# A change to a kernel

A Trainium2 kernel in raw Bass. Each change is traced through the code before it is run; then its result is given, and at the end why.

## The inputs

From the reference program:

~~~python
kernel_name = 'mk_recurrent_d2_jaxref_r8_63f2a5'
~~~

The reference program's inputs, by name, type and shape:

~~~text
L0_attn_x: float32 [2, 1024, 512]
L0_attn_Wq: float32 [512, 16, 32]
L0_attn_bq: float32 [16, 32]
L0_attn_Wk: float32 [512, 16, 8]
L0_attn_bk: float32 [16, 8]
L0_attn_Wv: float32 [512, 16, 8]
L0_attn_bv: float32 [16, 8]
L0_ffn_gate_w: float32 [513, 3]
L0_ffn_gate_b: float32 [3]
L0_ffn_w1: float32 [3, 512, 512]
L0_ffn_b1: float32 [3, 512]
L0_ffn_w2: float32 [3, 512, 512]
L0_ffn_b2: float32 [3, 512]
L1_attn_Wq: float32 [512, 512]
L1_attn_Wk: float32 [128, 512]
L1_attn_Wv: float32 [128, 512]
L1_attn_Wo: float32 [512, 512]
L1_ffn_qweight_gu: uint32 [64, 2752]
L1_ffn_qzeros_gu: uint32 [4, 344]
L1_ffn_scales_gu: float32 [4, 2752]
L1_ffn_g_idx_gu: int32 [512]
L1_ffn_qweight_down: uint32 [172, 512]
L1_ffn_qzeros_down: uint32 [10, 64]
L1_ffn_scales_down: float32 [10, 512]
L1_ffn_g_idx_down: int32 [1376]
~~~

## The kernel

This version passes the check below. Parts that the changes do not touch are left out, as marked.

~~~python
from contextlib import ExitStack
import concourse.bass as bass
from concourse import mybir
F32 = mybir.dt.float32
F32R = mybir.dt.float32r
U32 = mybir.dt.uint32
I32 = mybir.dt.int32
ALU = mybir.AluOpType
ACT = mybir.ActivationFunctionType
AX = mybir.AxisListType
P = 128
B, T, E = 2, 1024, 512
TOKENS = B * T
TILES = TOKENS // P
CH = 512
CHUNKS = TOKENS // CH
TPC = CH // P
KT = E // P
D, H, HKV = 16, 32, 8
G = H // HKV
EXPERTS = 3
EPS = 1e-5
QKV = 3 * D * HKV + EXPERTS + 1
NB = D * HKV
VISION = int(T * 0.3)
def flat(ap):
    return ap.rearrange("p a b -> p (a b)")
def three(pe, out, wh, wl, mh, ml, first, last):
    pe.matmul(out, wh, ml, start=first, stop=False)
    pe.matmul(out, wl, mh, start=False, stop=False)
    return pe.matmul(out, wh, mh, start=False, stop=last)
def layer0(nc, x, Wq, bq, Wk, bk, Wv, bv, gate_w, gate_b, w1, b1, w2, b2, ident_d, strength_d, x1_d):
    with ExitStack() as ctx:
        def sb(name, shape, dt=F32):
            return ctx.enter_context(nc.sbuf_tensor(name, shape, dt))
        def sem(name):
            return ctx.enter_context(nc.semaphore(name))
        SL, UB, WB, AB = 2, 3, 3, 3
        NF = SL * KT
        BT = TILES // B
        QB = 3 * NB
        BR = 32 + EXPERTS
        w1h, w1l = sb("w1h", [P, SL, KT, E], F32R), sb("w1l", [P, SL, KT, E], F32R)
        w2h, w2l = sb("w2h", [P, SL, KT, E], F32R), sb("w2l", [P, SL, KT, E], F32R)
        wst = sb("wst", [P, WB, KT, E])
        w3h, w3l = sb("w3h", [P, KT, QKV], F32R), sb("w3l", [P, KT, QKV], F32R)
        b2r = sb("b2r", [BR, E], F32R)
        b2on = sb("b2on", [BR, B, SL, P], F32R)
        b1_sb, b1m = sb("b1_sb", [P, EXPERTS, KT]), sb("b1m", [P, B, SL, 2, KT])
        ident, ones = sb("ident", [P, P]), sb("ones", [P, P])
        mean_var, stats = sb("mean_var", [P, TILES, 2]), sb("stats", [P, TILES, 6])
        nmean, rstd, nmr = sb("nmean", [P, TILES]), sb("rstd", [P, TILES]), sb("nmr", [P, TILES])
        neg_half, veps = sb("neg_half", [P, TILES]), sb("veps", [P, TILES])
        abs_sum, strength, weighed = sb("abs_sum", [P, TILES]), sb("strength", [P, 2, TILES]), sb("weighed", [P, 2, TILES])
        bias_row = sb("bias_row", [P, B, QKV])
        lrow = sb("lrow", [1, B, 3 * EXPERTS])
        means, ratio = sb("means", [P, 2]), sb("ratio", [P, 1])
        logits0, ge, rank = sb("logits0", [P, EXPERTS]), sb("ge", [P, EXPERTS]), sb("rank", [P, EXPERTS])
        sel = sb("sel", [P, 2, EXPERTS])
        msk, oh = sb("msk", [P, B, SL, 2]), sb("oh", [P, B, SL, EXPERTS])
        idx = sb("idx", [1, B, SL], I32)
        prods, sel_slot = sb("prods", [P, 2, SL, EXPERTS]), sb("sel_slot", [P, B, 2, SL])
        em, emo, msel = sb("em", [BR, EXPERTS]), sb("emo", [BR, SL, EXPERTS]), sb("msel", [BR, SL])
        xb = sb("xb", [P, UB, TPC, E])
        xn = sb("xn", [P, 2, E])
        xth, xtl = sb("xth", [P, KT, CH], F32R), sb("xtl", [P, KT, CH], F32R)
        t0 = sb("t0", [P, 2, CH])
        ah, al = sb("ah", [P, AB, CH], F32R), sb("al", [P, AB, CH], F32R)
        qkv = sb("qkv", [P, TPC, QKV])
        moe = sb("moe", [P, TPC, E])
        pa, pb = sb("pa", [P, D, D, HKV]), sb("pb", [P, D, HKV, D])
        sc, at = sb("sc", [P, D, D]), sb("at", [P, D, D])
        so = sb("so", [P, D, HKV])
        s_sb = sb("s_sb", [P, TPC, D, HKV])
        gl, gexp = sb("gl", [P, TPC, EXPERTS]), sb("gexp", [P, TPC, EXPERTS])
        gt = sb("gt", [P, 6, TPC])
        coef, coef2 = sb("coef", [P, TPC, SL]), sb("coef2", [P, TPC, SL])
        bank = ctx.enter_context(nc.psum_tensor("bank", [P, 8, 512], F32))
        smax = bank[:, 1, 0:D]
        rsum = bank[:, 1, D:3 * D].rearrange("p (u d) -> p u d", u=2)
        b2f = t0[0:BR, 0]
        qst, w3f = wst[:, WB - 1], flat(wst[:, 1])[:, 0:KT * QKV].rearrange("p (k q) -> p k q", k=KT)
        pa_row = pa[:, :, :, :].rearrange("p a b c -> p (a b c)")
        gwr, junk = pa_row[0:1, 0:E * EXPERTS], pa_row[0:1, E * EXPERTS:(E + 1) * EXPERTS + E - EXPERTS]
        magnitude = pb[:, :, :, :].rearrange("p a b c -> p (a b c)").rearrange("p (t e) -> p t e", t=TPC)
        qkv_row = flat(qkv[:, :, :])
        brow, bqr = qkv_row[0:1, 0:QB], qkv_row[0:1, QB:QB + E]
        x0n = s_sb[:, :, :, :].rearrange("p a b c -> p (a b c)")[0:1, :]
        xin = [sem(f"xin{u}") for u in range(UB)]
# ... lines 90 to 96 stand in the diff
        weighed_done, ratio_ps, routed, masked = (sem(n) for n in ("weighed_done", "ratio_ps", "routed", "masked"))
        hi_done, w1_ready, w2_ready = sem("hi_done"), sem("w1_ready"), sem("w2_ready")
        xn_ready, tp_ready, xth_ready, xtl_ready = sem("xn_ready"), sem("tp_ready"), sem("xth_ready"), sem("xtl_ready")
        qkv_ps, qkv_ready = sem("qkv_ps"), sem("qkv_ready")
        p1_done, redA, sc_ready, exp_done, p2_done, redB = (sem(n) for n in ("p1_done", "redA", "sc_ready", "exp_done", "p2_done", "redB"))
        gl_ready, gexp_ready, coef_ready = sem("gl_ready"), sem("gexp_ready"), sem("coef_ready")
        f1_ps, act_ready, sum_ready, split_ready = (sem(n) for n in ("f1_ps", "act_ready", "sum_ready", "split_ready"))
        f2_step, moe_first, moe_ready = sem("f2_step"), sem("moe_first"), sem("moe_ready")
        gate_ready, x1_ready = sem("gate_ready"), sem("x1_ready")
        x1v = x1_d.rearrange("(c t p) e -> p c t e", p=P, t=TPC)
        xv = x.rearrange("b (c t p) e -> p (b c) t e", p=P, t=TPC)
        def piece(c):
            return (xb[:, 0], xb[:, 1], xb[:, 2], moe[:, :, :])[c]
        def piece_in(c):
            return (xin[0], xin[1], xin[2], x3_in)[c]
        def turn_bank(t):
            return bank[:, (0, 2, 0, 3)[t]]
        def project_bank(t):
            return bank[:, (0, 2, 3, 0)[t]]
        def router_bank(b):
            return bank[:, (5, 0)[b]]
        block = ctx.enter_context(nc.Block())
        @block.sync
        def _(sp):
            for c in range(2):
                sp.dma_start(xb[:, c], xv[:, c]).then_inc(xin[c], 16)
            sp.dma_start(qst, Wq.rearrange("(k p) d h -> p k (d h)", p=P)).then_inc(qkv_in, 16)
            sp.dma_start(w3f[:, :, NB:2 * NB], Wk.rearrange("(k p) d h -> p k (d h)", p=P)).then_inc(qkv_in, 16)
            sp.dma_start(w3f[:, :, 2 * NB:3 * NB], Wv.rearrange("(k p) d h -> p k (d h)", p=P)).then_inc(qkv_in, 16)
# ... lines 126 to 131 stand in the diff
            sp.wait_ge(routed, 1)
            first = [sp.value_load(idx[0:1, 0, s:s + 1], min_val=0, max_val=EXPERTS - 1) for s in range(SL)]
            weights(0, first[0])
            sp.wait_ge(w3_lo, 1)
            weights(1, first[0])
            weights(2, first[1])
            sp.wait_ge(w1_ready, 1)
            weights(3, first[1])
            sp.wait_ge(routed, 2)
            second = [sp.value_load(idx[0:1, 1, s:s + 1], min_val=0, max_val=EXPERTS - 1) for s in range(SL)]
            sp.wait_ge(w2_ready, 1)
            weights(4, second[0])
            sp.wait_ge(w1_ready, 2)
            weights(5, second[0])
            sp.wait_ge(w2_ready, 2)
            weights(6, second[1])
            for c in range(CHUNKS):
                u = c % UB
                sp.wait_ge(x1_ready, (c + 1) * TPC)
                sp.dma_start(x1v[:, c], xb[:, u]).then_inc(xout[u], 16)
                if c == 0:
                    sp.wait_ge(xout[0], 16)
                    sp.dma_start(xb[:, 0], xv[:, UB]).then_inc(xin[0], 16)
                    sp.wait_ge(w1_ready, 3)
                    weights(7, second[1])
            sp.wait_ge(xout[0], 32)
            sp.wait_ge(xout[1], 16)
            sp.wait_ge(xout[2], 16)
        @block.gpsimd
        def _(pool):
            pool.memset(ones[:, :], 1.0)
            pool.memset(neg_half[:, :], -0.5)
            pool.memset(w3f[:, :, QKV - 1:QKV], 0.0)
            pool.memset(bias_row[:, :, QKV - 1:QKV], 0.0)
            pool.memset(oh[:, :, :, :], 0.0)
            pool.drain().then_inc(consts, 1)
            def scales(c):
                tiles = slice(c * TPC, c * TPC + TPC)
                pool.wait_ge(mean_done, c + 1)
                pool.tensor_scalar(veps[:, tiles], mean_var[:, tiles, 1], EPS, None, ALU.add)
                pool.drain()
                pool.tensor_tensor(rstd[:, tiles], veps[:, tiles], neg_half[:, tiles], ALU.pow)
                pool.drain()
                pool.tensor_tensor(nmr[:, tiles], nmean[:, tiles], rstd[:, tiles], ALU.mult).then_inc(rstd_done, 1)
            def low_part_w2(n):
                pool.wait_ge(hi_done, n + 1)
                s = n % 4 // 2
                pool.tensor_tensor(w2l[:, s], wst[:, n % WB], w2h[:, s].bitcast(F32), ALU.subtract).then_inc(w2_ready, 1)
            def scores(c, t):
                i = c * TPC + t
                pool.wait_ge(qkv_ready, i + 1)
                if i > 0:
                    pool.wait_ge(redA, i)
                q = qkv[:, t, 0:NB].rearrange("p (d o h) -> p d o h", o=1, h=HKV).broadcast_to([P, D, D, HKV])
                k = qkv[:, t, NB:2 * NB].rearrange("p (o e h) -> p o e h", o=1, h=HKV).broadcast_to([P, D, D, HKV])
                pool.tensor_tensor(pa[:, :, :, :], q, k, ALU.mult).then_inc(p1_done, 1)
            def mix(c, t):
                i = c * TPC + t
                pool.wait_ge(exp_done, i + 1)
                if i > 0:
                    pool.wait_ge(redB, i)
                a = at[:, :, :].rearrange("p d (o e) -> p d o e", o=1).broadcast_to([P, D, HKV, D])
                v = qkv[:, t, 2 * NB:3 * NB].rearrange("p (o e h) -> p o h e", o=1, h=HKV).broadcast_to([P, D, HKV, D])
                pool.tensor_tensor(pb[:, :, :, :], a, v, ALU.mult).then_inc(p2_done, 1)
            scales(0)
            scales(1)
            pool.wait_ge(w3_hi, 1)
            pool.tensor_tensor(w3l[:, :, :], w3f, w3h[:, :, :].bitcast(F32), ALU.subtract).then_inc(w3_lo, 1)
            scales(2)
            pool.wait_ge(lrow_ready, B)
            pool.wait_ge(w1_ready, 1)
            scores(0, 0)
            low_part_w2(1)
            scales(3)
            pool.wait_ge(abs_done, 3 * TPC)
            for c in range(CHUNKS):
                if c > 0:
                    scores(c, 0)
                for t in range(TPC):
                    if t + 1 < TPC:
                        scores(c, t + 1)
                    mix(c, t)
                    if t == 0 and c % 2 == 0:
                        low_part_w2(4 * (c // 2) + 3)
                if c == 1:
                    low_part_w2(5)
        @block.scalar
        def _(act):
            act.dma_start(ident[:, :], ident_d).then_inc(ident_in, 16)
            act.dma_start(gwr, gate_w[0:E].rearrange("(o a) e -> o (a e)", o=1)).then_inc(row_in, 16)
            act.dma_start(bqr, bq.rearrange("(o d) h -> o (d h)", o=1)).then_inc(row_in, 16)
            act.dma_start(brow[:, NB:2 * NB], bk.rearrange("(o d) h -> o (d h)", o=1)).then_inc(row_in, 16)
            act.dma_start(brow[:, 2 * NB:3 * NB], bv.rearrange("(o d) h -> o (d h)", o=1)).then_inc(row_in, 16)
# ... lines 225 to 231 stand in the diff
                act.wait_ge(piece_in(c), 16)
                act.wait_ge(mean_done, c + 1)
                for t in range(TPC):
                    k = c * TPC + t
                    if c < 2 and t % 2 == 0:
                        act.drain()
                    to = (bank[:, 6 + t % 2], bank[:, 6 + t % 2], magnitude[:, t], moe[:, t])[c]
                    act.activation(to, piece(c)[:, t], ACT.Abs, bias=nmean[:, k:k + 1],
                                   accum_out=abs_sum[:, k:k + 1]).then_inc(abs_done, 1)
            def first_token(b):
                k = b * BT
                act.wait_ge(rstd_done, 2 * b + 1)
                if b > 0:
                    act.wait_ge(lrow_ready, b)
                act.activation(x0n, piece(2 * b)[0:1, 0], ACT.Identity, bias=nmr[0:1, k:k + 1],
                               scale=rstd[0:1, k:k + 1]).then_inc(x0_ready, 1)
            def normalize(c, t):
                k = c * TPC + t
                if t == 0:
                    act.wait_ge(xin[c % UB], 16 * (c // UB + 1))
                    act.wait_ge(rstd_done, c + 1)
                if k >= 2:
                    act.wait_ge(tp_ready, k - 1)
                act.activation(xn[:, t % 2], xb[:, c % UB, t], ACT.Identity, bias=nmr[:, k:k + 1],
                               scale=rstd[:, k:k + 1]).then_inc(xn_ready, 1)
            def high_part_x(c, t):
                if c > 0 and t == 0:
                    act.wait_ge(f1_ps, c * NF)
                act.wait_ge(tp_ready, c * TPC + t + 1)
                act.activation(xth[:, :, t * P:t * P + P], turn_bank(t).rearrange("p (k q) -> p k q", k=KT),
                               ACT.Copy).then_inc(xth_ready, 1)
            def high_part_w(n):
                s = n % 4 // 2
                act.wait_ge(w_in[n % WB], 16 * (n // WB + 1))
                if n >= 4:
                    last = NF + s * KT + KT
                    act.wait_ge((f1_ps, f2_step)[n % 2], last)
                act.activation((w1h, w2h)[n % 2][:, s], wst[:, n % WB], ACT.Copy).then_inc(hi_done, 1)
            def functions(c, m):
                g, b, s, n = c * NF + m, c // 2, m // KT, m % KT
                act.wait_ge(f1_ps, g + 1)
                if g >= 2:
                    act.wait_ge(sum_ready, g - 1)
                for i, f in enumerate((ACT.Tanh, (ACT.Silu, ACT.Gelu)[s])):
                    to = (t0[:, m % 2], bank[:, 2 + m % 2])[i]
                    mm = act.activation(to, bank[:, 2 + m % 2], f, bias=b1m[:, b, s, i, n:n + 1], scale=msk[:, b, s, i:i + 1])
                mm.then_inc(act_ready, 1)
            def gate_silu(c, t):
                act.wait_ge(moe_ready, c * TPC + t + 1)
                if c + 1 < CHUNKS:
                    act.wait_ge(qkv_ready, (c + 2) * TPC)
                if t >= 1:
                    act.wait_ge(x1_ready, c * TPC + t)
                act.activation(bank[:, 0], moe[:, t], ACT.Silu).then_inc(gate_ready, 1)
            def exponentials(c, t):
                i = c * TPC + t
                act.wait_ge(sc_ready, i + 1)
                if i > 0:
                    act.wait_ge(p2_done, i)
                act.activation(at[:, :, :], sc[:, :, :], ACT.Exp, scale=D ** -0.5).then_inc(exp_done, 1)
            def first_slot(c):
                act.wait_ge(f2_step, c * NF + KT)
                act.wait_ge(coef_ready, c + 1)
                for t in range(TPC):
                    act.activation(moe[:, t], bank[:, 4 + t], ACT.Copy, scale=coef[:, t, 0:1]).then_inc(moe_first, 1)
            magnitudes(0)
            first_token(0)
            magnitudes(1)
            normalize(0, 0)
            normalize(0, 1)
            high_part_x(0, 0)
            act.wait_ge(q_summed, 1)
            act.activation(w3h[:, :, :], w3f, ACT.Copy).then_inc(w3_hi, 1)
            normalize(0, 2)
            high_part_x(0, 1)
# ... lines 307 to 316 stand in the diff
            magnitudes(2)
            for c in range(CHUNKS):
                for m in range(NF):
                    if m == 0:
                        act.wait_ge(masked, 2 + c // 2)
                    functions(c, m)
                    if m == 5:
                        first_slot(c)
                    if c == 0 and m in (0, 1):
                        high_part_w(2 + m)
                    if c == 0 and m == 2:
                        magnitudes(3)
                    if c == 1 and m in (4, 6):
                        high_part_w(4 + (m - 4) // 2)
                    if c == 2 and m in (0, 1):
                        high_part_w(6 + m)
                    if c > 0 and m < TPC:
                        gate_silu(c - 1, m)
                    if m == 1:
                        act.wait_ge(gl_ready, c + 1)
                        act.activation(gexp[:, :, :], gl[:, :, :], ACT.Exp).then_inc(gexp_ready, 1)
                        exponentials(c, 0)
                    if m in (2, 4, 6):
                        exponentials(c, m // 2)
                    if c + 1 < CHUNKS and m in (5, 6):
                        normalize(c + 1, m - 5)
                if c + 1 < CHUNKS:
                    high_part_x(c + 1, 0)
                    normalize(c + 1, 2)
                    high_part_x(c + 1, 1)
                    normalize(c + 1, 3)
                    high_part_x(c + 1, 2)
                    high_part_x(c + 1, 3)
            for t in range(TPC):
                gate_silu(CHUNKS - 1, t)
        @block.vector
        def _(dve):
            def statistics(c):
                tiles = range(c * TPC, c * TPC + TPC)
                dve.wait_ge(piece_in(c), 16)
                for t in tiles:
                    dve.bn_stats(stats[:, t], piece(c)[:, t - c * TPC])
                dve.drain()
                for t in tiles:
                    dve.bn_aggr(mean_var[:, t], stats[:, t])
                dve.drain()
                dve.tensor_scalar(nmean[:, tiles[0]:tiles[0] + TPC], mean_var[:, tiles[0]:tiles[0] + TPC, 0], -1.0, None,
                                  ALU.mult).then_inc(mean_done, 1)
            def low_part_x(c, t):
                dve.wait_ge(xth_ready, c * TPC + t + 1)
                dve.tensor_tensor(xtl[:, :, t * P:t * P + P], turn_bank(t).rearrange("p (k q) -> p k q", k=KT),
                                  xth[:, :, t * P:t * P + P].bitcast(F32), ALU.subtract).then_inc(xtl_ready, 1)
            def low_part_w1(n):
                dve.wait_ge(hi_done, n + 1)
                s = n % 4 // 2
                dve.tensor_tensor(w1l[:, s], wst[:, n % WB], w1h[:, s].bitcast(F32), ALU.subtract).then_inc(w1_ready, 1)
            def token_logits(b):
                gview = gwr.rearrange("p (a e) -> p e a", e=EXPERTS)
                dve.wait_ge(x0_ready, b + 1)
                for e in range(EXPERTS):
                    dve.tensor_tensor_reduce(junk, x0n, gview[:, e], 1.0, 0.0, ALU.mult, ALU.add, lrow[0:1, b, e:e + 1])
                    dve.drain()
                dve.drain().then_inc(lrow_ready, 1)
            def weigh(b):
                tiles = slice(b * BT, b * BT + BT)
                dve.wait_ge(abs_done, (b + 1) * BT)
                dve.wait_ge(rstd_done, 2 * b + 2)
                dve.tensor_tensor(abs_sum[:, tiles], abs_sum[:, tiles], rstd[:, tiles], ALU.mult)
                dve.drain()
                for k in range(2):
                    dve.tensor_tensor(weighed[:, k, tiles], strength[:, k, tiles], abs_sum[:, tiles], ALU.mult)
                dve.drain().then_inc(weighed_done, 1)
            def route(b):
                at_bank = router_bank(b)
                dve.wait_ge(lrow_ps, b + 1)
                dve.wait_ge(ratio_ps, b + 1)
                dve.tensor_copy(logits0[:, :], at_bank[:, 2 * BT:2 * BT + EXPERTS])
                dve.tensor_copy(ge[:, :], at_bank[:, 2 * BT + 2 * EXPERTS:2 * BT + 3 * EXPERTS])
                dve.tensor_reduce(means[:, :], at_bank[:, 0:2 * BT].rearrange("p (k t) -> p k t", k=2), AX.X, ALU.add)
                dve.drain()
# ... lines 397 to 402 left out
                gates = bias_row[:, b, QB:QB + EXPERTS]
                dve.scalar_tensor_tensor(out=gates, in0=at_bank[:, 2 * BT + EXPERTS:2 * BT + 2 * EXPERTS],
# ... lines 405 to 424 left out
            def masks(b):
# ... lines 426 to 432 left out
                for s, e in enumerate((2, 1)):
                    dve.tensor_scalar(b1m[:, b, s, 0], b1_sb[:, 0], msk[:, b, s, 0:1], None, ALU.mult)
                    dve.tensor_scalar(b1m[:, b, s, 1], b1_sb[:, e], msk[:, b, s, 1:2], None, ALU.mult)
                dve.drain()
                for i in range(2):
                    dve.tensor_tensor(prods[:, i], oh[:, b], sel[:, i:i + 1].broadcast_to([P, SL, EXPERTS]), ALU.mult)
                dve.tensor_tensor(emo[:, :, :], oh[0:BR, b], em[:, :].rearrange("p (o e) -> p o e", o=1).broadcast_to([BR, SL, EXPERTS]),
# ... lines 440 to 443 left out
                dve.drain()
                for s in range(SL):
                    dve.tensor_scalar(b2on[:, b, s], ones[0:BR, :], msel[:, s:s + 1], None, ALU.mult)
                dve.drain().then_inc(masked, 1)
            def projected(c, t):
                i = c * TPC + t
                dve.wait_ge(qkv_ps, i + 1)
                dve.tensor_tensor(qkv[:, t], project_bank(t)[:, 0:QKV], bias_row[:, c // 2], ALU.add).then_inc(qkv_ready, 1)
            def scores(c, t):
                dve.wait_ge(p1_done, c * TPC + t + 1)
                dve.tensor_reduce(sc[:, :, :], pa[:, :, :, :], AX.X, ALU.add).then_inc(redA, 1)
                dve.drain()
                dve.tensor_reduce(smax, sc[:, :, :], AX.X, ALU.max)
                dve.drain()
                dve.tensor_tensor(sc[:, :, :], sc[:, :, :], smax.rearrange("p (d o) -> p d o", o=1).broadcast_to([P, D, D]),
                                  ALU.subtract).then_inc(sc_ready, 1)
            def sums(c, t):
                dve.wait_ge(exp_done, c * TPC + t + 1)
                dve.tensor_reduce(rsum[:, t % 2], at[:, :, :], AX.X, ALU.add)
                dve.drain()
                dve.reciprocal(rsum[:, t % 2], rsum[:, t % 2])
            def mix(c, t):
                dve.wait_ge(p2_done, c * TPC + t + 1)
                dve.tensor_reduce(so[:, :, :], pb[:, :, :, :], AX.X, ALU.add).then_inc(redB, 1)
                dve.drain()
                dve.tensor_tensor(s_sb[:, t], so[:, :, :], rsum[:, t % 2].rearrange("p (d o) -> p d o", o=1).broadcast_to([P, D, HKV]),
                                  ALU.mult)
            def gate_shift(c):
                lg = qkv[:, :, QB:QB + EXPERTS]
                dve.tensor_reduce(gt[:, 0], lg, AX.X, ALU.max)
                dve.drain()
                dve.tensor_tensor(gl[:, :, :], lg, gt[:, 0].rearrange("p (t o) -> p t o", o=1).broadcast_to([P, TPC, EXPERTS]),
                                  ALU.subtract).then_inc(gl_ready, 1)
            def gate(c):
                b = c // 2
                dve.wait_ge(gexp_ready, c + 1)
                dve.tensor_reduce(gt[:, 0], gexp[:, :, :], AX.X, ALU.add)
                dve.tensor_tensor(gt[:, 1], gexp[:, :, 0], gexp[:, :, 1], ALU.max)
                dve.tensor_tensor(gt[:, 2], gexp[:, :, 0], gexp[:, :, 1], ALU.min)
                dve.drain()
                dve.tensor_tensor(gt[:, 3], gt[:, 1], gexp[:, :, 2], ALU.min)
                dve.tensor_tensor(gt[:, 4], gt[:, 1], gexp[:, :, 2], ALU.max)
                dve.drain()
                dve.tensor_tensor(gt[:, 5], gt[:, 3], gt[:, 2], ALU.max)
                dve.scalar_tensor_tensor(out=gt[:, 0], in0=gt[:, 0], scalar=1e-8, in1=gt[:, 4], op0=ALU.mult, op1=ALU.add)
                dve.drain()
                dve.tensor_tensor(gt[:, 0], gt[:, 0], gt[:, 5], ALU.add)
                dve.drain()
                dve.reciprocal(gt[:, 1], gt[:, 0])
                dve.drain()
                dve.tensor_tensor(gt[:, 4], gt[:, 4], gt[:, 1], ALU.mult)
                dve.tensor_tensor(gt[:, 5], gt[:, 5], gt[:, 1], ALU.mult)
                dve.drain()
                for i, dst in enumerate((coef, coef2)):
                    val = gt[:, 4 + i].rearrange("p (t o) -> p t o", o=1).broadcast_to([P, TPC, SL])
                    dve.tensor_tensor(dst[:, :, :], val, sel_slot[:, b, i:i + 1].broadcast_to([P, TPC, SL]), ALU.mult)
                dve.drain()
                dve.tensor_tensor(coef[:, :, :], coef[:, :, :], coef2[:, :, :], ALU.add).then_inc(coef_ready, 1)
            def sum_functions(c, m):
                dve.wait_ge(act_ready, c * NF + m + 1)
                dve.tensor_tensor(bank[:, 2 + m % 2], bank[:, 2 + m % 2], t0[:, m % 2], ALU.add).then_inc(sum_ready, 1)
            def low_part_a(c, m):
                g = c * NF + m
                if g >= AB:
                    dve.wait_ge(f2_step, g - AB + 1)
                dve.drain()
                dve.tensor_copy(ah[:, g % AB], bank[:, 2 + m % 2])
                dve.drain()
                dve.tensor_tensor(al[:, g % AB], bank[:, 2 + m % 2], ah[:, g % AB].bitcast(F32), ALU.subtract).then_inc(split_ready, 1)
            def second_slot(c):
                dve.wait_ge(moe_first, (c + 1) * TPC)
                dve.wait_ge(f2_step, (c + 1) * NF)
                for t in range(TPC):
                    dve.scalar_tensor_tensor(out=moe[:, t], in0=bank[:, 4 + t], scalar=coef[:, t, 1:2],
                                             in1=moe[:, t], op0=ALU.mult, op1=ALU.add).then_inc(moe_ready, 1)
            def finish(c, t):
                dve.wait_ge(gate_ready, c * TPC + t + 1)
                m4 = bank[:, 0].rearrange("p (a g) -> p a g", g=G)
                s4 = s_sb[:, t].rearrange("p d (h o) -> p (d h) o", o=1).broadcast_to([P, NB, G])
                dve.tensor_tensor(m4, m4, s4, ALU.mult)
# ... lines 524 to 530 stand in the diff
                dve.tensor_tensor(b2r[32:BR], b2f[32:BR], b2r[32:BR].bitcast(F32), ALU.subtract)
            dve.memset(b2f, 0.0)
            dve.drain().then_inc(masked, 1)
            statistics(0)
            statistics(1)
            dve.wait_ge(row_in, 16 * (4 + 2 * B))
            token_logits(0)
# ... lines 538 to 544 stand in the diff
            route(0)
            low_part_x(0, 2)
            low_part_x(0, 3)
            dve.tensor_reduce(brow[:, 0:NB], bqr.rearrange("p (d g) -> p d g", g=G), AX.X, ALU.add)
            dve.drain().then_inc(row_ready, 1)
            second_biases()
            masks(0)
            dve.wait_ge(row_ps, 1)
            for b in range(B):
                dve.tensor_copy(bias_row[:, b, 0:QB], bank[:, 4, 0:QB])
            dve.drain()
            statistics(2)
            projected(0, 0)
            projected(0, 1)
            low_part_w1(0)
            token_logits(1)
            projected(0, 2)
            projected(0, 3)
            for c in range(CHUNKS):
                if c > 0:
                    for t in range(3):
                        projected(c, t)
                if c > 0:
                    scores(c, 0)
                    projected(c, 3)
                dve.drain()
                for m in range(NF):
                    sum_functions(c, m)
                    low_part_a(c, m)
                    if m == NF - 1 and c + 1 < CHUNKS:
                        low_part_x(c + 1, 0)
                        low_part_x(c + 1, 1)
                    if m == 0:
                        gate_shift(c)
                    if c > 0 and m < TPC:
                        finish(c - 1, m)
                    if m == 1:
                        sums(c, 0)
                    if m in (1, 3, 5):
                        scores(c, (m + 1) // 2)
                    if m in (2, 4, 6):
                        mix(c, m // 2 - 1)
                        sums(c, m // 2)
                    if m == 3:
                        gate(c)
                    if c == 0 and m == 0:
                        statistics(3)
                        scores(0, 0)
                    if c == 0 and m == 1:
                        low_part_w1(2)
                    if c == 0 and m == 4:
                        weigh(1)
                    if c == 0 and m == 6:
                        route(1)
                        masks(1)
                    if c == 1 and m == 5:
                        low_part_w1(4)
                    if c == 2 and m == 1:
                        low_part_w1(6)
                mix(c, TPC - 1)
                if c + 1 < CHUNKS:
                    low_part_x(c + 1, 2)
                    low_part_x(c + 1, 3)
                second_slot(c)
            for t in range(TPC):
                finish(CHUNKS - 1, t)
        @block.tensor
        def _(pe):
            def turn(c, t):
                k = c * TPC + t
                pe.wait_ge(xn_ready, k + 1)
                if t == 2:
                    pe.wait_ge(xtl_ready, k - 1)
                if c > 0 and t in (1, 3):
                    pe.wait_ge(split_ready, c * NF - (t == 1))
                for e in range(KT):
                    mm = pe.transpose(turn_bank(t)[:, e * P:e * P + P], xn[:, t % 2, e * P:e * P + P], ident[:, :])
                mm.then_inc(tp_ready, 1)
            def project(c):
                for t in range(TPC):
# ... lines 625 to 633 left out
            def router(b):
                pe.wait_ge(lrow_ready, b + 1)
                pe.matmul(router_bank(b)[:, 2 * BT:2 * BT + 3 * EXPERTS], ones[0:1, :], lrow[0:1, b], start=True, stop=True).then_inc(lrow_ps, 1)
# ... lines 637 to 667 left out
            pe.wait_ge(ident_in, 16)
# ... lines 669 to 678 left out
            pe.wait_ge(masked, 2)
# ... lines 680 to 708 left out
def layer1_projections(nc, Wq, Wk, Wv, ident_d, rotate_d, cos_d, sin_d, x1_d, q_scr, k_scr, xth, xtl, v_all,
                       qz_gu, sc_gu, gi_gu, qz_d, sc_d, gi_d, shift_d, lane_shift_d, row_d, s_gu_scr, z_gu_scr, gi_scr,
                       hot_gu, hot_d, sd, zd, lane_shift, lent):
    with ExitStack() as ctx:
        def sb(name, shape, dt=F32):
            return ctx.enter_context(nc.sbuf_tensor("c_" + name, shape, dt))
        def sem(name):
            return ctx.enter_context(nc.semaphore("c_" + name))
# ... lines 717 to 738 left out
        w_in, ident_in, table_in = sem("w_in"), sem("ident_in"), sem("table_in")
# ... lines 740 to 833 left out
        def _(act):
            act.dma_start(ident[:, :], ident_d).then_inc(ident_in, 16)
            act.dma_start(rotate[:, :], rotate_d).then_inc(ident_in, 16)
# ... lines 837 to 974 left out
        def _(pe):
# ... lines 976 to 979 left out
            pe.wait_ge(ident_in, 32)
# ... lines 981 to 1025 left out
        def sem(name):
            return ctx.enter_context(nc.semaphore("d_" + name))
# ... lines 1028 to 1302 left out
def layer1_attention(nc, ident_d, mask_d, fixed_d, q_scr, k_scr, v_all, ctx_sb):
    with ExitStack() as ctx:
        def sb(name, shape, dt=F32):
            return ctx.enter_context(nc.sbuf_tensor("f_" + name, shape, dt))
        def sem(name):
            return ctx.enter_context(nc.semaphore("f_" + name))
# ... lines 1309 to 1329 left out
        st_ps, exp_done, masked, av_done, vst_ready = (sem(n) for n in ("st_ps", "exp_done", "masked", "av_done", "vst_ready"))
# ... lines 1331 to 1391 left out
        def _(pool):
# ... lines 1393 to 1396 left out
            def step(c, g, todo, before, after, second):
                n = g[0]
                h, k = UNITS[c // 2]
                if diagonal(h, k):
# ... lines 1401 to 1403 left out
                    pool.affine_select(out=p, in_=p, compare_op=ALU.is_ge, fill=0.0, base=0,
                                       pattern=[[0, 2], [1, P]], channel_multiplier=-1).then_inc(masked, 1)
# ... lines 1406 to 1489 left out
        def _(pe):
# ... lines 1491 to 1515 left out
            def weighed(g, i):
# ... lines 1517 to 1520 left out
                if diagonal(h, k):
                    pe.wait_ge(masked, n * DIAG + 2 * sum(diagonal(*unit) for unit in UNITS[:i + 1]))
# ... lines 1523 to 1573 left out
        def sem(name):
            return ctx.enter_context(nc.semaphore("g_" + name))
# ... lines 1576 to 1685 left out
def program(nc, i, out, x1=None):
    x1_d = nc.dram_tensor("x1_d", [TOKENS, E], F32).ap() if x1 is None else x1
    if x1 is None:
        layer0(nc, i["L0_attn_x"], i["L0_attn_Wq"], i["L0_attn_bq"], i["L0_attn_Wk"], i["L0_attn_bk"], i["L0_attn_Wv"],
               i["L0_attn_bv"], i["L0_ffn_gate_w"], i["L0_ffn_gate_b"], i["L0_ffn_w1"], i["L0_ffn_b1"], i["L0_ffn_w2"],
               i["L0_ffn_b2"], i["ident_d"], i["strength_d"], x1_d)
# ... lines 1692 to 1714 left out
def shape_constants():
# ... lines 1716 to 1721 left out
    c["strength_d"] = np.stack([text / f((T - VISION) * E), ~text / f(VISION * E)], 1).astype(f)
# ... lines 1723 to 1758 left out
~~~

## The check

Each version is built for the chip and then run in the instruction-level simulator with its race detector on. The run must end, and the outputs must be finite and agree with the reference within bounds. A version can fail by a data race, a semaphore race, a deadlock, NaN or inf, wrong values, a read of memory that it has not written, or a refusal by the build. The simulator fills memory that was never written with NaN and refuses most reads of bytes that still belong to an earlier tile.

## Change 1, to the kernel above

~~~diff
--- before.py
+++ after.py
@@ -90,7 +90,7 @@
         x3_in = sem("x3_in")
         xout = [sem(f"xout{u}") for u in range(UB)]
         w_in = [sem(f"w_in{u}") for u in range(WB)]
-        qkv_in, ident_in, row_in, small_in = sem("qkv_in"), sem("ident_in"), sem("row_in"), sem("small_in")
+        qkv_in, ident_in, row_in, strength_in, small_in = (sem(n) for n in ("qkv_in", "ident_in", "row_in", "strength_in", "small_in"))
         consts, mean_done, rstd_done, abs_done = sem("consts"), sem("mean_done"), sem("rstd_done"), sem("abs_done")
         q_summed, w3_hi, w3_lo = sem("q_summed"), sem("w3_hi"), sem("w3_lo")
         row_ready, row_ps, x0_ready, lrow_ready, lrow_ps = (sem(n) for n in ("row_ready", "row_ps", "x0_ready", "lrow_ready", "lrow_ps"))
@@ -126,6 +126,10 @@
             sp.dma_start(w3f[:, :, QB:QB + EXPERTS], gate_w[0:E].rearrange("(k p) e -> p k e", p=P)).then_inc(qkv_in, 16)
             sp.dma_start(xb[:, 2], xv[:, 2]).then_inc(xin[2], 16)
             sp.dma_start(moe[:, :, :], xv[:, 3]).then_inc(x3_in, 16)
+            sp.dma_start(b1_sb[:, :, :], b1.rearrange("e (k p) -> p e k", p=P), allow_slow_non_contiguous=True).then_inc(small_in, 16)
+            sp.wait_ge(masked, 1)
+            sp.dma_start(b2f[0:EXPERTS], b2).then_inc(small_in, 16)
+            sp.dma_start(b2f[32:BR], b2).then_inc(small_in, 16)
             def weights(n, which):
                 w = (w1, w2)[n % 2]
                 sp.dma_start(wst[:, n % WB], w[bass.ds(which, 1)].rearrange("e (k p) f -> p (e k) f", p=P)).then_inc(w_in[n % WB], 16)
@@ -225,7 +229,7 @@
             for b in range(B):
                 act.dma_start(lrow[:, b, EXPERTS:2 * EXPERTS], gate_w[E:E + 1]).then_inc(row_in, 16)
                 act.dma_start(lrow[:, b, 2 * EXPERTS:], gate_b.rearrange("(o e) -> o e", o=1)).then_inc(row_in, 16)
-            act.dma_start(strength[:, :, :], strength_d).then_inc(small_in, 16)
+            act.dma_start(strength[:, :, :], strength_d).then_inc(strength_in, 16)
             act.wait_ge(consts, 1)
             act.activation(weighed[:, 0, 0:1], neg_half[:, 0:1], ACT.Abs)
             def magnitudes(c):
@@ -307,10 +311,6 @@
             normalize(0, 3)
             high_part_x(0, 2)
             high_part_x(0, 3)
-            act.dma_start(b1_sb[:, :, :], b1.rearrange("e (k p) -> p e k", p=P), allow_slow_non_contiguous=True).then_inc(small_in, 16)
-            act.wait_ge(masked, 1)
-            act.dma_start(b2f[0:EXPERTS], b2).then_inc(small_in, 16)
-            act.dma_start(b2f[32:BR], b2).then_inc(small_in, 16)
             first_token(1)
             high_part_w(0)
             high_part_w(1)
@@ -524,7 +524,7 @@
                 dve.drain()
                 dve.tensor_tensor(xb[:, c % UB, t], bank[:, 0], xb[:, c % UB, t], ALU.add).then_inc(x1_ready, 1)
             def second_biases():
-                dve.wait_ge(small_in, 64)
+                dve.wait_ge(small_in, 48)
                 dve.tensor_tensor(em[:, :], ident[0:BR, 0:EXPERTS], ident[0:BR, 32:BR], ALU.add)
                 dve.tensor_copy(b2r[:, :], b2f)
                 dve.drain()
@@ -538,7 +538,7 @@
             dve.wait_ge(consts, 1)
             dve.wait_ge(qkv_in, 64)
             dve.tensor_reduce(w3f[:, :, 0:NB], qst.rearrange("p k (d g) -> p k d g", g=G), AX.X, ALU.add).then_inc(q_summed, 1)
-            dve.wait_ge(small_in, 16)
+            dve.wait_ge(strength_in, 16)
             weigh(0)
             low_part_x(0, 0)
             low_part_x(0, 1)
~~~

### Trace

1. The hunks in order.
   - Semaphore line: adds `strength_in` beside `qkv_in`, `ident_in`, `row_in`, `small_in`.
   - SP: after the load of `moe`, adds the load of `b1_sb`, `sp.wait_ge(masked, 1)`, and two loads into `b2f` (partitions 0 to 2 and 32 to 34), each adding 16 to `small_in`.
   - ACT start: the `strength` load now increments `strength_in`.
   - ACT after `high_part_x(0, 3)`: the same three loads and the wait on `masked` are removed.
   - DVE `second_biases`: the threshold on `small_in` goes from 64 to 48.
   - DVE before `weigh(0)`: the wait moves from `small_in` to `strength_in`, both at 16.

2. Semaphore creation. The generator form calls `sem(n)` five times and unpacks into five names in matching order. Layer 0 had roughly sixty semaphores and now has one more. Trainium skill gives 256 hardware semaphores per NeuronCore, of which some are reserved, so a single extra one in this scope is small. The name `strength_in` repeats no other name printed in layer 0. Nothing here stops the build.

3. Counts on `strength_in`. The only increment is 16, from `act.dma_start(strength[:, :, :], strength_d)`. The only wait is `dve.wait_ge(strength_in, 16)`. The skill page on DMA says that only the full 16 means that all data landed, and no other DMA shares this semaphore, so no mixture of partial increments can satisfy the wait. `weigh(0)` follows it and reads `strength[:, k, tiles]`; `weigh(1)` comes later on the same queue. The bytes are ordered for both readers.

4. Counts on `small_in`. Could 48 be reached without one of the three loads? The increments are now 16 for `b1_sb`, 16 for `b2f[0:3]` and 16 for `b2f[32:35]`, which total exactly 48. Full completion of all three is needed for the wait in `second_biases`. The former total was 64 with `strength` included, so the constants agree: 64 - 16 = 48. There is no intermediate wait left on `small_in`, so the three DMAs may be in flight together and finish in any order. The question of a stale `small_in` threshold closes on `dve.wait_ge(small_in, 48)`.

5. The SP wait on `masked`. Could it block the queue? DVE begins with `dve.memset(b2f, 0.0)` and `dve.drain().then_inc(masked, 1)`, before `statistics(0)` and with no wait in front. So `masked` reaches 1 without any action by SP. SP's own loads that the other engines need first (`xin`, `qkv_in`, `x3_in`) are issued before this wait. After it SP goes on to `sp.wait_ge(routed, 1)`, a far later event. No cycle forms here.

6. Increments of `masked`: 1 from the memset, 2 at the end of `masks(0)`, 3 from `masks(1)`, all on DVE. The waits are SP at 1, PE at 2 (`pe.wait_ge(masked, 2)`), ACT at 2 + c // 2. They are all on drains of this one engine, so they come in queue order and each threshold has one meaning. The drained increment orders the memset of `t0[0:BR, 0]` before the two DMAs that overwrite its partitions 0 to 2 and 32 to 34. They write disjoint partitions, so they need no order between themselves.

7. Earlier issue into `b2f`. The alias is `b2f = t0[0:BR, 0]`, 35 partitions by 512 columns. Do other users of `t0` run between the memset and the new, earlier DMA? The printed uses are `to = (t0[:, m % 2], ...)` in `functions` and `t0[:, m % 2]` in `sum_functions`. ACT's first, `functions(0, 0)`, sits behind `act.wait_ge(masked, 2)`. `masked` is 2 only after `second_biases()` waited for 48 and `masks(0)` drained. DMA write, DVE read and ACT overwrite are therefore in a chain. `magnitudes` writes banks 6 and 7, `pb` and `moe`, not `t0`. The printed uses leave the slot free.

8. Earlier issue into `b1_sb`. It is its own allocation. The printed readers are `b1_sb[:, 0]` and `b1_sb[:, e]` in `masks`, and `masks(0)` follows `second_biases()` on DVE. No earlier writer is printed. All 128 x 3 x 4 values come from the one DMA, whose completion is part of the 48. The transfer makes 1536 short runs, about 96 per engine at sixteen engines, far below the 65,535 descriptor limit the Trainium skill states for HWDGE. SP is a HWDGE issuer like ACT, there is no cast or transpose, and the non-contiguous flag travels with the call.

9. What the removed lines ordered. ACT formerly issued the loads after `high_part_x(0, 3)`, so DVE's wait for 64 also told DVE that ACT had reached there. Does some DVE access after `second_biases` depend on that? Before it DVE runs `low_part_x(0, 3)`, which waits `xth_ready` for 0 * 4 + 3 + 1 = 4. That increment belongs to `high_part_x(0, 3)` itself, so DVE already holds the same knowledge. The fact is kept by `dve.wait_ge(xth_ready, c * TPC + t + 1)`.

10. `second_biases` also reads `ident`, loaded by ACT with `ident_in`, while DVE has no printed wait on it. The chain is `pe.wait_ge(ident_in, 16)`, the transposes, `tp_ready`, ACT's `high_part_x`, `xth_ready`, DVE's `low_part_x(0, 0)`. It never used `small_in`, so it survives.

11. ACT's lost `wait_ge(masked, 1)`. The operations next to it are now `high_part_x(0, 3)` and `first_token(1)`. The latter waits `rstd_done` at 3 and `lrow_ready` at 1 before writing `x0n`; `high_part_w(0)` and `high_part_w(1)` wait `w_in`. None touches `t0` or needs the memset. ACT reaches the first `t0` write only after `masked` 2, which implies 1. Nothing was guarded by the removed wait alone.

12. The new SP wait and the weight slots. `weights(0, ...)` still follows `routed` 1 and `weights(1, ...)` follows `w3_lo`; the destinations `wst[:, n % WB]` and their guards are unchanged. Delay on SP does not alter an order that relies on semaphores. PSUM banks are not touched.

13. Weighing: the riskiest new access is the early DMA into `b2f`, since it shares bytes with `t0`. It is closed before by `sp.wait_ge(masked, 1)` and after by `dve.wait_ge(small_in, 48)` with ACT's `masked` wait at 2. The left-out lines print no known user of these names, and nothing printed leaves a gap. The forecast is that the version passes.

Verdict before the run: it passes the check (chance of passing: 95 in 100).

### Result

The version passed the check. It also gave the right result on a Trainium2 chip.

## Why change 1 passed

A near version failed with a semaphore race:

~~~text
SemaphoreRace: DVE (I-733) waits for semaphore $113 small_in >= 16, which can be met by SP (I-60) (incremented it to 16) and also by SP (I-63) (incremented it to 64): on hardware the wait may pass after either.
~~~

From that version to this one:

~~~diff
--- before.py
+++ after.py
@@ -91,5 +91,5 @@
         xout = [sem(f"xout{u}") for u in range(UB)]
         w_in = [sem(f"w_in{u}") for u in range(WB)]
-        qkv_in, ident_in, row_in, small_in = sem("qkv_in"), sem("ident_in"), sem("row_in"), sem("small_in")
+        qkv_in, ident_in, row_in, strength_in, small_in = (sem(n) for n in ("qkv_in", "ident_in", "row_in", "strength_in", "small_in"))
         consts, mean_done, rstd_done, abs_done = sem("consts"), sem("mean_done"), sem("rstd_done"), sem("abs_done")
         q_summed, w3_hi, w3_lo = sem("q_summed"), sem("w3_hi"), sem("w3_lo")
@@ -230,5 +230,5 @@
                 act.dma_start(lrow[:, b, EXPERTS:2 * EXPERTS], gate_w[E:E + 1]).then_inc(row_in, 16)
                 act.dma_start(lrow[:, b, 2 * EXPERTS:], gate_b.rearrange("(o e) -> o e", o=1)).then_inc(row_in, 16)
-            act.dma_start(strength[:, :, :], strength_d).then_inc(small_in, 16)
+            act.dma_start(strength[:, :, :], strength_d).then_inc(strength_in, 16)
             act.wait_ge(consts, 1)
             act.activation(weighed[:, 0, 0:1], neg_half[:, 0:1], ACT.Abs)
@@ -525,5 +525,5 @@
                 dve.tensor_tensor(xb[:, c % UB, t], bank[:, 0], xb[:, c % UB, t], ALU.add).then_inc(x1_ready, 1)
             def second_biases():
-                dve.wait_ge(small_in, 64)
+                dve.wait_ge(small_in, 48)
                 dve.tensor_tensor(em[:, :], ident[0:BR, 0:EXPERTS], ident[0:BR, 32:BR], ALU.add)
                 dve.tensor_copy(b2r[:, :], b2f)
@@ -539,5 +539,5 @@
             dve.wait_ge(qkv_in, 64)
             dve.tensor_reduce(w3f[:, :, 0:NB], qst.rearrange("p k (d g) -> p k d g", g=G), AX.X, ALU.add).then_inc(q_summed, 1)
-            dve.wait_ge(small_in, 16)
+            dve.wait_ge(strength_in, 16)
             weigh(0)
             low_part_x(0, 0)
~~~

The fragile place is the wait before `weigh(0)`, which reads `strength`. While ACT issued the `strength` load and, much later on the same queue, the three bias loads, `small_in >= 16` could only mean `strength`. In the kernel before the change the later loads follow `high_part_x(0, 3)`, which waits for `tp_ready` at 4. PE's `turn(0, 2)` must come first, and it waits for `xtl_ready` at 1 from `low_part_x(0, 0)`, which DVE runs only after its `small_in` wait and `weigh(0)`. So the bias loads were issued only after that wait had passed.

Moving the bias loads to SP removes that order: SP issues the `b1_sb` load without waiting for anything, and the `b2f` loads after `masked` 1, which DVE raises long before its `small_in` wait. The near version kept `strength` on `small_in`: its message says DVE's `small_in >= 16` "can be met by SP (I-60)" and "also by SP (I-63)". I-60 is likely the `b1_sb` load and I-63 the last `b2f` load. The wait could then pass before `strength` has landed. Here `strength` has its own `strength_in`, with one increment of 16 and one wait at 16. `small_in` keeps three loads and one wait at 48, the full total.

The deciding rule is in the message, a wait that different increments can meet, and the DMA skill page agrees: two DMAs in flight on one semaphore can satisfy a wait early.

The moved `b2f` loads stay ordered by `sp.wait_ge(masked, 1)` and DVE's `wait_ge(small_in, 48)`. What the near version would do on a chip is not run.

The trace in hindsight. The forecast was right. Step 3 decided it: `strength_in` has the single increment of 16, so "no other DMA shares this semaphore". Step 4 recounts 16 + 16 + 16 = 48 correctly. 

Step 13 ranked the early `b2f` load as riskiest, while the near version's run shows the shared semaphore was the place that fails. Steps 6, 7 and 8 rested partly on left-out lines in `masks` and PE. The pass in the simulator, and the right result on the chip, show no fault from those lines.

To carry over. When DMA loads that share a semaphore move to another issuing queue, check every partial-count wait on that semaphore: it may have been sound only because the later loads were issued after that wait had already passed.
